# Raw-Bass Mamba block plus ternary FFN with post-layernorms: five hand-synchronised engine programs over 16 sequences

A Trainium2 kernel in raw Bass, reviewed for correctness before it was run.

## The reference

~~~python
import numpy as np
import jax
import jax.numpy as jnp
def _softmax(x, axis=-1):
    return jax.nn.softmax(x, axis=axis)
def _gelu(x):
    return jax.nn.gelu(x, approximate=True)
def _silu(x):
    return jax.nn.silu(x)
def _sigmoid(x):
    return jax.nn.sigmoid(x)
def _layernorm(x, axis=-1, eps=1e-05):
    m = jnp.mean(x, axis=axis, keepdims=True)
    v = jnp.var(x, axis=axis, keepdims=True)
    return (x - m) / jnp.sqrt(v + eps)
def _scatter_add(tgt, idx, src, axis=0):
    return tgt.at[idx].add(src)
def _segment_sum(src, seg, n):
    return jax.ops.segment_sum(src, seg, n)
kernel_name = 'mk_seq_postln_d1_jaxref_r4_f0510f'
def setup_inputs(seed: int=0):
    np.random.seed(seed)
    _w = jnp.asarray
    def _L0_attn_setup():
        import jax, jax.numpy as jnp
        import numpy as np
        DIM = 256
        D_STATE = 16
        EXPAND = 2
        D_CONV = 4
        D_INNER = DIM * EXPAND
        DT_RANK = (DIM + 15) // 16
        BATCH = 2
        SEQ = 256
        def _selective_scan(u, delta, A, B, C, D):
            dA = jnp.exp(jnp.einsum('bld,dn->lbdn', delta, A))
            dBu = jnp.einsum('bld,bln,bdl->lbdn', delta, B, u)
            Ct = jnp.transpose(C, (1, 0, 2))
            def step(carry, inp):
                a, bu, c = inp
                carry = a * carry + bu
                y = jnp.einsum('bdn,bn->bd', carry, c)
                return (carry, y)
            x0 = jnp.zeros(dA.shape[1:], dA.dtype)
            _, ys = jax.lax.scan(step, x0, (dA, dBu, Ct))
            y = jnp.transpose(ys, (1, 2, 0))
            return y + u * D[:, None]
        key = jax.random.key(seed)
        ks = jax.random.split(key, 8)
        s = 0.02
        A = jnp.broadcast_to(jnp.arange(1, D_STATE + 1, dtype=jnp.float32), (D_INNER, D_STATE))
        return {'x': jax.random.normal(ks[0], (BATCH, SEQ, DIM), jnp.float32), 'in_w': jax.random.normal(ks[1], (2 * D_INNER, DIM), jnp.float32) * s, 'conv_w': jax.random.normal(ks[2], (D_INNER, 1, D_CONV), jnp.float32) * s, 'conv_b': jnp.zeros((D_INNER,), jnp.float32), 'xproj_w': jax.random.normal(ks[3], (DT_RANK + 2 * D_STATE, D_INNER), jnp.float32) * s, 'dt_w': jax.random.normal(ks[4], (D_INNER, DT_RANK), jnp.float32) * s, 'dt_b': jax.random.normal(ks[5], (D_INNER,), jnp.float32) * s, 'A_log': jnp.log(A), 'D': jnp.ones((D_INNER,), jnp.float32), 'out_w': jax.random.normal(ks[6], (DIM, D_INNER), jnp.float32) * s}
    _L0_attn_in = _L0_attn_setup()
    def _L0_ffn_setup():
        import jax, jax.numpy as jnp
        import numpy as np
        D_IN, D_HID = (256, 1024)
        def _ternary(key, shape):
            return jax.random.randint(key, shape, -1, 2).astype(jnp.float32)
        def _tlin(x, w, s):
            return jnp.einsum('bsi,oi->bso', x, w) * s
        key = jax.random.key(seed)
        ks = jax.random.split(key, 12)
        inv = lambda fan: 1.0 / np.sqrt(fan).astype(np.float32)
        return {'x': jax.random.normal(ks[0], (4, 512, D_IN), dtype=jnp.float32), 'w1_w': _ternary(ks[1], (D_HID, D_IN)), 'w1_s': jax.random.uniform(ks[2], (D_HID,), dtype=jnp.float32) * inv(D_IN), 'w2_w': _ternary(ks[3], (D_HID, D_IN)), 'w2_s': jax.random.uniform(ks[4], (D_HID,), dtype=jnp.float32) * inv(D_IN), 'h1_w': _ternary(ks[5], (D_HID, D_HID)), 'h1_s': jax.random.uniform(ks[6], (D_HID,), dtype=jnp.float32) * inv(D_HID), 'h2_w': _ternary(ks[7], (D_HID, D_HID)), 'h2_s': jax.random.uniform(ks[8], (D_HID,), dtype=jnp.float32) * inv(D_HID), 'w3_w': _ternary(ks[9], (D_IN, D_HID)), 'w3_s': jax.random.uniform(ks[10], (D_IN,), dtype=jnp.float32) * inv(D_HID)}
    _L0_ffn_in = _L0_ffn_setup()
    _d = {'L0_attn_x': _L0_attn_in['x'], 'L0_attn_in_w': _L0_attn_in['in_w'], 'L0_attn_conv_w': _L0_attn_in['conv_w'], 'L0_attn_conv_b': _L0_attn_in['conv_b'], 'L0_attn_xproj_w': _L0_attn_in['xproj_w'], 'L0_attn_dt_w': _L0_attn_in['dt_w'], 'L0_attn_dt_b': _L0_attn_in['dt_b'], 'L0_attn_A_log': _L0_attn_in['A_log'], 'L0_attn_D': _L0_attn_in['D'], 'L0_attn_out_w': _L0_attn_in['out_w'], 'L0_ffn_w1_w': _L0_ffn_in['w1_w'], 'L0_ffn_w1_s': _L0_ffn_in['w1_s'], 'L0_ffn_w2_w': _L0_ffn_in['w2_w'], 'L0_ffn_w2_s': _L0_ffn_in['w2_s'], 'L0_ffn_h1_w': _L0_ffn_in['h1_w'], 'L0_ffn_h1_s': _L0_ffn_in['h1_s'], 'L0_ffn_h2_w': _L0_ffn_in['h2_w'], 'L0_ffn_h2_s': _L0_ffn_in['h2_s'], 'L0_ffn_w3_w': _L0_ffn_in['w3_w'], 'L0_ffn_w3_s': _L0_ffn_in['w3_s']}
    _x0 = _d['L0_attn_x']
    _d['L0_attn_x'] = jax.random.normal(jax.random.fold_in(jax.random.key(seed), 1), (16, 512, 256), dtype=_x0.dtype)
    del _x0
    return _d
def reference(L0_attn_x, L0_attn_in_w, L0_attn_conv_w, L0_attn_conv_b, L0_attn_xproj_w, L0_attn_dt_w, L0_attn_dt_b, L0_attn_A_log, L0_attn_D, L0_attn_out_w, L0_ffn_w1_w, L0_ffn_w1_s, L0_ffn_w2_w, L0_ffn_w2_s, L0_ffn_h1_w, L0_ffn_h1_s, L0_ffn_h2_w, L0_ffn_h2_s, L0_ffn_w3_w, L0_ffn_w3_s):
    def _L0_attn_ref(x, in_w, conv_w, conv_b, xproj_w, dt_w, dt_b, A_log, D, out_w):
        import jax, jax.numpy as jnp
        import numpy as np
        DIM = 256
        D_STATE = 16
        EXPAND = 2
        D_CONV = 4
        D_INNER = DIM * EXPAND
        DT_RANK = (DIM + 15) // 16
        BATCH = 2
        SEQ = 256
        def _selective_scan(u, delta, A, B, C, D):
            dA = jnp.exp(jnp.einsum('bld,dn->lbdn', delta, A))
            dBu = jnp.einsum('bld,bln,bdl->lbdn', delta, B, u)
            Ct = jnp.transpose(C, (1, 0, 2))
            def step(carry, inp):
                a, bu, c = inp
                carry = a * carry + bu
                y = jnp.einsum('bdn,bn->bd', carry, c)
                return (carry, y)
            x0 = jnp.zeros(dA.shape[1:], dA.dtype)
            _, ys = jax.lax.scan(step, x0, (dA, dBu, Ct))
            y = jnp.transpose(ys, (1, 2, 0))
            return y + u * D[:, None]
        b, l, d = x.shape
        xr = x @ in_w.T
        xx, res = jnp.split(xr, 2, axis=-1)
        xx = jnp.transpose(xx, (0, 2, 1))
        xx = jax.lax.conv_general_dilated(xx, conv_w, window_strides=(1,), padding=[(D_CONV - 1, 0)], dimension_numbers=('NCH', 'OIH', 'NCH'), feature_group_count=D_INNER) + conv_b[None, :, None]
        xx = jax.nn.silu(xx)
        A = -jnp.exp(A_log)
        x_dbl = jnp.einsum('bdl,kd->blk', xx, xproj_w)
        delta, B, C = jnp.split(x_dbl, [DT_RANK, DT_RANK + D_STATE], axis=-1)
        delta = jax.nn.softplus(delta @ dt_w.T + dt_b)
        y = _selective_scan(xx, delta, A, B, C, D)
        y = y * jax.nn.silu(jnp.transpose(res, (0, 2, 1)))
        return jnp.transpose(y, (0, 2, 1)) @ out_w.T
    def _L0_ffn_ref(x, w1_w, w1_s, w2_w, w2_s, h1_w, h1_s, h2_w, h2_s, w3_w, w3_s):
        import jax, jax.numpy as jnp
        import numpy as np
        D_IN, D_HID = (256, 1024)
        def _ternary(key, shape):
            return jax.random.randint(key, shape, -1, 2).astype(jnp.float32)
        def _tlin(x, w, s):
            return jnp.einsum('bsi,oi->bso', x, w) * s
        h = jax.nn.silu(_tlin(x, w1_w, w1_s)) * _tlin(x, w2_w, w2_s)
        h = jax.nn.gelu(_tlin(h, h1_w, h1_s), approximate=False)
        h = jax.nn.gelu(_tlin(h, h2_w, h2_s), approximate=False)
        return _tlin(h, w3_w, w3_s)
    x = L0_attn_x
    x = _layernorm(x + _L0_attn_ref(x, L0_attn_in_w, L0_attn_conv_w, L0_attn_conv_b, L0_attn_xproj_w, L0_attn_dt_w, L0_attn_dt_b, L0_attn_A_log, L0_attn_D, L0_attn_out_w), axis=-1)
    x = _layernorm(x + _L0_ffn_ref(x, L0_ffn_w1_w, L0_ffn_w1_s, L0_ffn_w2_w, L0_ffn_w2_s, L0_ffn_h1_w, L0_ffn_h1_s, L0_ffn_h2_w, L0_ffn_h2_s, L0_ffn_w3_w, L0_ffn_w3_s), axis=-1)
    return x
_drawn_inputs = setup_inputs
def setup_inputs(seed=0):
    import zlib
    import numpy as np
    out = dict(_drawn_inputs(seed))
    spreads = {'L0_attn_conv_b': (0.0, 0.8), 'L0_attn_D': (1.0, 0.6)}
    factors = {'L0_attn_in_w': 8.0,
     'L0_attn_conv_w': 8.0,
     'L0_attn_xproj_w': 8.0,
     'L0_attn_dt_w': 8.0,
     'L0_attn_dt_b': 8.0,
     'L0_attn_A_log': 8.0,
     'L0_attn_out_w': 8.0,
     'L0_ffn_w1_w': 8.0,
     'L0_ffn_w1_s': 8.0,
     'L0_ffn_w2_w': 8.0,
     'L0_ffn_w2_s': 8.0,
     'L0_ffn_h1_w': 8.0,
     'L0_ffn_h1_s': 8.0,
     'L0_ffn_h2_w': 8.0,
     'L0_ffn_h2_s': 8.0,
     'L0_ffn_w3_w': 8.0,
     'L0_ffn_w3_s': 8.0}
    for name, (base, spread) in spreads.items():
        noise = np.random.default_rng([zlib.crc32(name.encode()), seed]).standard_normal(out[name].shape)
        drawn = base * np.exp(spread * noise) if base else spread * noise
        out[name] = jnp.asarray(drawn.astype(out[name].dtype))
    for name, factor in factors.items():
        out[name] = (out[name] * factor).astype(out[name].dtype)
    return out
~~~

## The kernel

A first version; none has passed the check yet.

The kernel computes a selective-scan attention layer and a gated three-layer FFN, each followed by a residual layernorm. It pipelines the FFN of sequence b-1 under the scan of sequence b. FFN weights are split once into rounded float32r high and low parts in DRAM, and a runtime flag skips the low part when every residual is zero. Four PSUM banks serve the attention jobs in rotation and four serve the FFN. All ordering uses monotone semaphores whose targets are computed from the loop variable.

~~~python
from contextlib import ExitStack
import concourse.bass as bass
from concourse import mybir
F32 = mybir.dt.float32
F32R = mybir.dt.float32r
I32 = mybir.dt.int32
ALU = mybir.AluOpType
ACT = mybir.ActivationFunctionType
P = 128
BATCH, SEQ, DIM = 16, 512, 256
INNER, STATES, RANK, TAPS, HIDDEN = 512, 16, 16, 4, 1024
KD = DIM // P
DC = INNER // P
HC = HIDDEN // P
TT = SEQ // P
TILES = STATES * DC
DBL = RANK + 2 * STATES
EPS = 1e-5
C_CONV, C_CONVB, C_D, C_DTB, C_ALOG = 0, TAPS, TAPS + 1, TAPS + 2, TAPS + 3
CHAN = TAPS + 3 + STATES
L1_SLOTS, W3_SLOTS = HC // 2, 2
SLOTS = L1_SLOTS + 2 * HC + W3_SLOTS
SLOT_COLS = HC * P
RING = 4
BANKS = 4
J_XT, J_XX, J_DBL, J_RES, J_DT = 0, 2, 6, 7, 11
J_TILE = 15
J_OUT = J_TILE + TILES
J_X1T = J_OUT + 2
ATTN_JOBS = J_X1T + KD
FRONT_JOBS = J_TILE
TAIL_JOBS = 2 + KD
BC_RING = 4
WORK = 6
LEAD = 3
X32 = 4
GELU_PHASE = 4
GELU_AT = [32, 40, 50, 58]
L1_AT = 3
def build(nc, x, in_wT, chan, xproj_wT, dt_wT, out_wT, ffn_w, ffn_s, w3_s, ident_in, out):
    bc_dram = nc.dram_tensor("bc_rows", [BATCH, 2 * STATES, SEQ], F32, kind="Internal").ap()
    w_dram = nc.dram_tensor("split_weights", [2, SLOTS, P, SLOT_COLS], F32, kind="Internal").ap()
    with ExitStack() as ctx:
        def sb(name, shape, dt=F32):
            return ctx.enter_context(nc.sbuf_tensor(name, shape, dt))
        def sem(name):
            return ctx.enter_context(nc.semaphore(name))
        ident = sb("ident", [P, P])
        inw = sb("inw", [P, KD, 2 * INNER])
        outw = sb("outw", [P, DC, DIM])
        xprojw = sb("xprojw", [P, DC, DBL])
        dtw = sb("dtw", [RANK, INNER])
        ch = sb("ch", [P, DC, CHAN])
        fs = sb("fs", [P, 4, HC])
        w3s = sb("w3s", [P, DIM])
        conv_half = sb("conv_half", [P, DC, TAPS + 1])
        a_neg = sb("a_neg", [P, DC, STATES])
        s1_half = sb("s1_half", [P, HC])
        s12_half = sb("s12_half", [P, HC])
        minus_half = sb("minus_half", [P, TT])
        eps = sb("eps", [P, TT])
        ones = sb("ones", [P, 1])
        low_sums = sb("low_sums", [P, SLOTS])
        low_sum = sb("low_sum", [P, 1])
        low_flag = sb("low_flag", [1, 1])
        xt = sb("xt", [P, TT, DIM])
        xT = sb("xT", [P, KD, SEQ])
        u = sb("u", [P, DC, SEQ])
        v = sb("v", [P, DC, SEQ])
        delta = sb("delta", [P, DC, SEQ])
        y = sb("y", [P, DC, SEQ])
        xdbl = sb("xdbl", [DBL, SEQ])
        bc = sb("bc", [P, BC_RING, 2, SEQ])
        work = sb("work", [P, WORK, SEQ])
        ring = sb("ring", [P, RING, SLOT_COLS], F32R)
        x1 = sb("x1", [P, TT, DIM])
        x1T_hi = sb("x1T_hi", [P, KD, SEQ], F32R)
        x1T_lo = sb("x1T_lo", [P, KD, SEQ], F32R)
        ha_hi = sb("ha_hi", [P, HC, SEQ], F32R)
        ha_lo = sb("ha_lo", [P, HC, SEQ], F32R)
        hb_hi = sb("hb_hi", [P, HC, SEQ], F32R)
        hb_lo = sb("hb_lo", [P, HC, SEQ], F32R)
        gate = sb("gate", [P, 2, SEQ])
        x32 = sb("x32", [P, X32, SEQ])
        out_st = sb("out_st", [P, TT, DIM])
        stats = sb("stats", [P, TT, 6])
        stats_seen = sb("stats_seen", [P, 1])
        mv = sb("mv", [P, TT, 2])
        var_eps = sb("var_eps", [P, TT])
        rstd = sb("rstd", [P, TT])
        raw = work[:, 0:4, :].rearrange("p (s a) l -> p s (a l)", s=2)
        split_hi = ha_hi[:, 0:4, :].rearrange("p (s a) l -> p s (a l)", s=2)
        split_lo = ha_lo[:, 0:4, :].rearrange("p (s a) l -> p s (a l)", s=2)
        sp_w = work[:, 0:DC, :]
        apsum = [ctx.enter_context(nc.psum_tensor(f"apsum{i}", [P, SEQ], F32)) for i in range(BANKS)]
        fpsum = [ctx.enter_context(nc.psum_tensor(f"fpsum{i}", [P, SEQ], F32)) for i in range(BANKS)]
        const_loaded = sem("const_loaded")
        raw_loaded = [sem(f"raw_loaded{i}") for i in range(2)]
        split_stored = [sem(f"split_stored{i}") for i in range(2)]
        x_loaded = sem("x_loaded")
        bc_stored = sem("bc_stored")
        bc_loaded = [sem(f"bc_loaded{i}") for i in range(BC_RING)]
        ring_loaded = [sem(f"ring_loaded{i}") for i in range(RING)]
        out_stored = sem("out_stored")
        const_dve = sem("const_dve")
        const_exp = sem("const_exp")
        const_pool = sem("const_pool")
        split_hi_done = sem("split_hi_done")
        split_lo_done = sem("split_lo_done")
        split_sum_done = sem("split_sum_done")
        low_summed = sem("low_summed")
        low_total = sem("low_total")
        flag_ready = sem("flag_ready")
        pe_front = sem("pe_front")
        pe_tail = sem("pe_tail")
        pe_l1 = sem("pe_l1")
        pe_hid = sem("pe_hid")
        pe_w3 = sem("pe_w3")
        xT_ready = sem("xT_ready")
        conv_base = sem("conv_base")
        conv_taps = sem("conv_taps")
        u_tanh = sem("u_tanh")
        u_ready = sem("u_ready")
        v_tanh = sem("v_tanh")
        v_ready = sem("v_ready")
        xdbl_ready = sem("xdbl_ready")
        dt_ready = sem("dt_ready")
        act_softplus = sem("act_softplus")
        dve_softplus = sem("dve_softplus")
        y_init = sem("y_init")
        du_ready = sem("du_ready")
        dA_ready = sem("dA_ready")
        dBu_ready = sem("dBu_ready")
        scan_done = sem("scan_done")
        hC_done = sem("hC_done")
        y_added = sem("y_added")
        y_gated = sem("y_gated")
        z_ready = sem("z_ready")
        ln_stats = sem("ln_stats")
        ln_aggr = sem("ln_aggr")
        ln_eps = sem("ln_eps")
        ln_rstd = sem("ln_rstd")
        x1_ready = sem("x1_ready")
        x1_hi = sem("x1_hi")
        x1_lo = sem("x1_lo")
        l1_tanh = sem("l1_tanh")
        l1_gate = sem("l1_gate")
        l1_x32 = sem("l1_x32")
        gelu_x32 = sem("gelu_x32")
        ffn_hi = sem("ffn_hi")
        ffn_lo = sem("ffn_lo")
        w3_scaled = sem("w3_scaled")
        z2_ready = sem("z2_ready")
        out_ready = sem("out_ready")
        block = ctx.enter_context(nc.Block())
        CONST_LOADS, CONST_DVE = 8, 7
        def wait_attn_bank(eng, job, b):
            if job < BANKS:
                prev, row = {0: J_OUT + 1, 1: J_X1T, 2: J_X1T + 1, 3: J_OUT}[job], b - 1
            else:
                prev, row = job - BANKS, b
            if isinstance(row, int) and row < 0:
                return
            if prev < J_XX:
                eng.wait_ge(xT_ready, row * KD + (prev + 1))
            elif prev < J_DBL:
                eng.wait_ge(conv_taps, row * (DC * (TAPS - 1)) + (DC * (TAPS - 2) + prev - J_XX + 1))
            elif prev < J_RES:
                eng.wait_ge(xdbl_ready, row + 1)
            elif prev < J_DT:
                eng.wait_ge(v_ready, row * DC + (prev - J_RES + 1))
            elif prev < J_TILE:
                eng.wait_ge(dt_ready, row * DC + (prev - J_DT + 1))
            elif prev < J_OUT:
                eng.wait_ge(hC_done, row * TILES + (prev - J_TILE + 1))
            elif prev < J_X1T:
                eng.wait_ge(z_ready, row * 2 + (prev - J_OUT + 1))
            else:
                eng.wait_ge(x1_lo, row * KD + (prev - J_X1T + 1))
        @block.sync
        def _(sp):
            for dst, src in ((ident[:], ident_in), (inw[:], in_wT), (ch[:], chan), (xprojw[:], xproj_wT),
                             (dtw[:], dt_wT), (outw[:], out_wT), (fs[:], ffn_s),
                             (w3s[:], w3_s.partition_broadcast(P))):
                sp.dma_start(dst, src).then_inc(const_loaded, 16)
            sp.dma_start(xt[:], x[0]).then_inc(x_loaded, 16)
            for s in range(2):
                sp.dma_start(raw[:, s, :], ffn_w[s]).then_inc(raw_loaded[s], 16)
            def store_parts(i, s):
                sp.wait_ge(split_lo_done, 2 * i + (s + 1))
                sp.dma_start(w_dram[0, 2 * i + s], split_hi[:, s, :].bitcast(F32)).then_inc(split_stored[s], 16)
                sp.dma_start(w_dram[1, 2 * i + s], split_lo[:, s, :].bitcast(F32)).then_inc(split_stored[s], 16)
            with sp.Fori(0, SLOTS // 2 - 1) as i:
                for s in range(2):
                    store_parts(i, s)
                    sp.wait_ge(split_sum_done, 2 * i + (s + 1))
                    sp.dma_start(raw[:, s, :], ffn_w[2 * i + (s + 2)]).then_inc(raw_loaded[s], 16)
            for s in range(2):
                store_parts(SLOTS // 2 - 1, s)
            for s in range(2):
                sp.wait_ge(split_stored[s], 16 * SLOTS)
            sp.wait_ge(flag_ready, 1)
            general = sp.value_load(low_flag[0:1, 0:1].bitcast(I32))
            def store_bc(b):
                sp.wait_ge(xdbl_ready, b + 1)
                sp.dma_start(bc_dram[b], xdbl[RANK:DBL, :]).then_inc(bc_stored, 16)
            def load_weights(f, entries, parts):
                for e in entries:
                    if e >= RING:
                        slot = (e - RING) // parts
                        if slot < L1_SLOTS:
                            sp.wait_ge(pe_l1, f * 2 * HC + 4 * (slot + 1))
                        elif slot < L1_SLOTS + 2 * HC:
                            sp.wait_ge(pe_hid, f * 2 * HC + (slot - L1_SLOTS + 1))
                        else:
                            sp.wait_ge(pe_w3, f * 2 + 2)
                    sp.dma_start(ring[:, e % RING, :].bitcast(F32),
                                 w_dram[e % parts, e // parts]).then_inc(ring_loaded[e % RING], 16)
            def store_out(f):
                sp.wait_ge(out_ready, f * TT + TT)
                sp.dma_start(out[f], out_st[:]).then_inc(out_stored, 16)
            def program(parts):
                with sp.Fori(1, BATCH) as b:
                    sp.wait_ge(x1_ready, b * TT)
                    sp.dma_start(xt[:], x[b]).then_inc(x_loaded, 16)
                    load_weights(b - 1, range(RING), parts)
                    store_bc(b)
                    load_weights(b - 1, range(RING, SLOTS * parts), parts)
                    store_out(b - 1)
                sp.wait_ge(x1_ready, BATCH * TT)
                load_weights(BATCH - 1, range(SLOTS * parts), parts)
                store_out(BATCH - 1)
            store_bc(0)
            with sp.If(general > 0):
                program(2)
            with sp.Else():
                program(1)
            sp.wait_ge(out_stored, 16 * BATCH)
            sp.wait_ge(bc_stored, 16 * BATCH)
        @block.tensor
        def _(pe):
            pe.wait_ge(const_loaded, 16 * CONST_LOADS)
            pe.wait_ge(const_dve, CONST_DVE)
            pe.wait_ge(low_summed, 1)
            nc.tensor.matmul(fpsum[0][0:1, 0:1], low_sum[:], ones[:], start=True, stop=True).then_inc(low_total, 1)
            pe.wait_ge(flag_ready, 1)
            general = pe.value_load(low_flag[0:1, 0:1].bitcast(I32))
            def front(b):
                pe.wait_ge(x_loaded, b * 16 + 16)
                for k in range(KD):
                    wait_attn_bank(pe, J_XT + k, b)
                    for t in range(TT):
                        mm = nc.tensor.transpose(apsum[(J_XT + k) % BANKS][:, t * P:(t + 1) * P],
                                                 xt[:, t, k * P:(k + 1) * P], ident[:])
                    mm.then_inc(pe_front, 1)
                pe.wait_ge(xT_ready, b * KD + KD)
                def in_proj(job, col):
                    wait_attn_bank(pe, job, b)
                    for k in range(KD):
                        mm = nc.tensor.matmul(apsum[job % BANKS][:], inw[:, k, col * P:(col + 1) * P], xT[:, k, :],
                                              start=(k == 0), stop=(k == KD - 1))
                    mm.then_inc(pe_front, 1)
                for c in range(DC):
                    in_proj(J_XX + c, c)
                wait_attn_bank(pe, J_DBL, b)
                pe.wait_ge(u_ready, b * DC + DC)
                for c in range(DC):
                    mm = nc.tensor.matmul(apsum[J_DBL % BANKS][0:DBL, :], xprojw[:, c, :], u[:, c, :],
                                          start=(c == 0), stop=(c == DC - 1))
                mm.then_inc(pe_front, 1)
                for c in range(DC):
                    in_proj(J_RES + c, DC + c)
                pe.wait_ge(xdbl_ready, b + 1)
                for c in range(DC):
                    wait_attn_bank(pe, J_DT + c, b)
                    nc.tensor.matmul(apsum[(J_DT + c) % BANKS][:], dtw[:, c * P:(c + 1) * P], xdbl[0:RANK, :],
                                     start=True, stop=True).then_inc(pe_front, 1)
            def tail(b):
                pe.wait_ge(y_gated, b + 1)
                for i in range(2):
                    wait_attn_bank(pe, J_OUT + i, b)
                    for h in range(2):
                        t = 2 * i + h
                        for c in range(DC):
                            mm = nc.tensor.matmul(apsum[(J_OUT + i) % BANKS][:, h * DIM:(h + 1) * DIM],
                                                  y[:, c, t * P:(t + 1) * P], outw[:, c, :],
                                                  start=(c == 0), stop=(c == DC - 1))
                    mm.then_inc(pe_tail, 1)
                pe.wait_ge(x1_ready, b * TT + TT)
                for k in range(KD):
                    wait_attn_bank(pe, J_X1T + k, b)
                    for t in range(TT):
                        mm = nc.tensor.transpose(apsum[(J_X1T + k) % BANKS][:, t * P:(t + 1) * P],
                                                 x1[:, t, k * P:(k + 1) * P], ident[:])
                    mm.then_inc(pe_tail, 1)
            def wait_ring(f, slot, parts):
                for e in range(slot * parts, (slot + 1) * parts):
                    loads = len(range(e % RING, SLOTS * parts, RING))
                    pe.wait_ge(ring_loaded[e % RING], f * (16 * loads) + 16 * (e // RING + 1))
            def ffn(f, parts):
                pe.wait_ge(x1_lo, f * KD + KD)
                for slot in range(L1_SLOTS):
                    wait_ring(f, slot, parts)
                    for q in range(4):
                        job = 4 * slot + q
                        if job >= BANKS:
                            if job % 2:
                                pe.wait_ge(l1_x32, f * HC + (job - BANKS) // 2 + 1)
                            else:
                                pe.wait_ge(l1_gate, f * HC + (job - BANKS) // 2 + 1)
                        steps = [(p, k, a) for p in range(parts) for k in range(KD) for a in (x1T_hi, x1T_lo)]
                        for n, (p, k, a) in enumerate(steps):
                            w = ring[:, (slot * parts + p) % RING, (q * KD + k) * P:(q * KD + k + 1) * P]
                            mm = nc.tensor.matmul(fpsum[job % BANKS][:], w, a[:, k, :],
                                                  start=(n == 0), stop=(n == len(steps) - 1))
                        mm.then_inc(pe_l1, 1)
                for i in range(2 * HC):
                    src_hi, src_lo = (ha_hi, ha_lo) if i < HC else (hb_hi, hb_lo)
                    if i % HC == 0:
                        pe.wait_ge(ffn_lo, f * (3 * HC) + HC * (1 + i // HC))
                    slot = L1_SLOTS + i
                    wait_ring(f, slot, parts)
                    job = 2 * HC + i
                    if i < BANKS:
                        if job % 2:
                            pe.wait_ge(l1_x32, f * HC + (job - BANKS) // 2 + 1)
                        else:
                            pe.wait_ge(l1_gate, f * HC + (job - BANKS) // 2 + 1)
                    else:
                        pe.wait_ge(gelu_x32, f * (2 * HC) + (i - BANKS + 1))
                    steps = [(p, k, a) for p in range(parts) for k in range(HC) for a in (src_hi, src_lo)]
                    for n, (p, k, a) in enumerate(steps):
                        w = ring[:, (slot * parts + p) % RING, k * P:(k + 1) * P]
                        mm = nc.tensor.matmul(fpsum[job % BANKS][:], w, a[:, k, :],
                                              start=(n == 0), stop=(n == len(steps) - 1))
                    mm.then_inc(pe_hid, 1)
                pe.wait_ge(ffn_lo, f * (3 * HC) + 3 * HC)
                for h in range(W3_SLOTS):
                    wait_ring(f, L1_SLOTS + 2 * HC + h, parts)
                for i in range(2):
                    job = 4 * HC + i
                    pe.wait_ge(gelu_x32, f * (2 * HC) + (2 * HC - BANKS + i + 1))
                    for h in range(2):
                        t = 2 * i + h
                        steps = [(p, k, a) for p in range(parts) for k in range(HC) for a in (ha_hi, ha_lo)]
                        for n, (p, k, a) in enumerate(steps):
                            slot = L1_SLOTS + 2 * HC + k // 4
                            w = ring[:, (slot * parts + p) % RING, (k % 4) * DIM:(k % 4 + 1) * DIM]
                            mm = nc.tensor.matmul(fpsum[job % BANKS][:, h * DIM:(h + 1) * DIM],
                                                  a[:, k, t * P:(t + 1) * P], w,
                                                  start=(n == 0), stop=(n == len(steps) - 1))
                    mm.then_inc(pe_w3, 1)
            def program(parts):
                with pe.Fori(1, BATCH) as b:
                    front(b)
                    ffn(b - 1, parts)
                    tail(b)
                ffn(BATCH - 1, parts)
            front(0)
            tail(0)
            with pe.If(general > 0):
                program(2)
            with pe.Else():
                program(1)
        @block.scalar
        def _(act):
            act.wait_ge(const_loaded, 16 * CONST_LOADS)
            nc.scalar.activation(a_neg[:], ch[:, :, C_ALOG:], ACT.Exp).then_inc(const_exp, 1)
            def split_slot(i, s):
                act.wait_ge(raw_loaded[s], 16 * i + 16)
                nc.scalar.activation(split_hi[:, s, :], raw[:, s, :], ACT.Copy).then_inc(split_hi_done, 1)
                act.wait_ge(split_lo_done, 2 * i + (s + 1))
                nc.scalar.activation(raw[:, s, :], split_lo[:, s, :].bitcast(F32), ACT.Abs,
                                     accum_out=low_sums[:, bass.ds(2 * i + s, 1)]).then_inc(split_sum_done, 1)
            for s in range(2):
                split_slot(0, s)
            with act.Fori(1, SLOTS // 2) as i:
                for s in range(2):
                    act.wait_ge(split_stored[s], 32 * i)
                    split_slot(i, s)
            def load_bc(b, n):
                if not (isinstance(b, int) and b == 0 and n < BC_RING):
                    last = (n - BC_RING + 1) * DC
                    act.wait_ge(hC_done, b * TILES + last)
                act.dma_start(bc[:, n % BC_RING], bc_dram[b].rearrange("(r n) l -> n r l", n=STATES)[n]
                              .partition_broadcast(P)).then_inc(bc_loaded[n % BC_RING], 16)
            def front(b):
                for k in range(KD):
                    act.wait_ge(pe_front, b * FRONT_JOBS + (J_XT + k + 1))
                    nc.scalar.activation(xT[:, k, :], apsum[(J_XT + k) % BANKS][:], ACT.Copy).then_inc(xT_ready, 1)
                for c in range(DC):
                    act.wait_ge(pe_front, b * FRONT_JOBS + (J_XX + c + 1))
                    nc.scalar.activation(u[:, c, :], apsum[(J_XX + c) % BANKS][:], ACT.Identity,
                                         bias=conv_half[:, c, TAPS:], scale=conv_half[:, c, TAPS - 1:TAPS]
                                         ).then_inc(conv_base, 1)
                for c in range(DC):
                    act.wait_ge(conv_taps, b * (DC * (TAPS - 1)) + (DC * (TAPS - 2) + c + 1))
                    nc.scalar.activation(delta[:, c, :], u[:, c, :], ACT.Tanh).then_inc(u_tanh, 1)
                act.wait_ge(pe_front, b * FRONT_JOBS + (J_DBL + 1))
                nc.scalar.activation(xdbl[:], apsum[J_DBL % BANKS][0:DBL, :], ACT.Copy).then_inc(xdbl_ready, 1)
                for c in range(DC):
                    act.wait_ge(pe_front, b * FRONT_JOBS + (J_RES + c + 1))
                    nc.scalar.activation(v[:, c, :], apsum[(J_RES + c) % BANKS][:], ACT.Tanh).then_inc(v_tanh, 1)
                act.wait_ge(bc_stored, b * 16 + 16)
                for n in range(BC_RING):
                    load_bc(b, n)
                act.wait_ge(dt_ready, b * DC + DC)
                nc.scalar.activation(y[:], delta[:], ACT.Abs).then_inc(act_softplus, 1)
                act.wait_ge(act_softplus, b * 3 + 1)
                nc.scalar.activation(y[:], y[:], ACT.Exp, scale=-1.0).then_inc(act_softplus, 1)
                act.wait_ge(dve_softplus, b * 4 + 2)
                nc.scalar.activation(sp_w, sp_w, ACT.Ln).then_inc(act_softplus, 1)
                act.wait_ge(dve_softplus, b * 4 + 3)
                for c in range(DC):
                    nc.scalar.activation(y[:, c, :], u[:, c, :], ACT.Copy, scale=ch[:, c, C_D:C_D + 1]
                                         ).then_inc(y_init, 1)
            def exp_tile(b, s):
                n, c = s // DC, s % DC
                wait_attn_bank(act, J_TILE + s, b)
                nc.scalar.activation(apsum[(J_TILE + s) % BANKS][:], delta[:, c, :], ACT.Exp,
                                     scale=a_neg[:, c, n:n + 1]).then_inc(dA_ready, 1)
                if n + 2 >= BC_RING and n + 2 < STATES and c == DC - 1:
                    load_bc(b, n + 2)
            def l1_gate_tanh(f, o):
                act.wait_ge(pe_l1, f * 2 * HC + (2 * o + 1))
                if o >= 2:
                    act.wait_ge(l1_x32, f * HC + (o - 1))
                nc.scalar.activation(gate[:, o % 2, :], fpsum[2 * o % BANKS][:], ACT.Tanh,
                                     scale=s1_half[:, o:o + 1]).then_inc(l1_tanh, 1)
            def l1_split_hi(f, o):
                act.wait_ge(l1_x32, f * HC + (o + 1))
                nc.scalar.activation(ha_hi[:, o, :], x32[:, o % X32, :], ACT.Copy).then_inc(ffn_hi, 1)
            def gelu_phase(f, g):
                for i in range(g * GELU_PHASE, (g + 1) * GELU_PHASE):
                    act.wait_ge(pe_hid, f * 2 * HC + (i + 1))
                    act.wait_ge(ffn_lo, f * (3 * HC) + (HC + i - X32 + 1))
                    nc.scalar.activation(x32[:, (HC + i) % X32, :], fpsum[(2 * HC + i) % BANKS][:], ACT.Gelu,
                                         scale=fs[:, 2 + i // HC, i % HC:i % HC + 1]).then_inc(gelu_x32, 1)
                for i in range(g * GELU_PHASE, (g + 1) * GELU_PHASE):
                    act.wait_ge(gelu_x32, f * 2 * HC + (i + 1))
                    if i == HC:
                        act.wait_ge(pe_hid, f * 2 * HC + HC)
                    dst = hb_hi if i < HC else ha_hi
                    nc.scalar.activation(dst[:, i % HC, :], x32[:, (HC + i) % X32, :], ACT.Copy).then_inc(ffn_hi, 1)
            def tail(b):
                for k in range(KD):
                    act.wait_ge(pe_tail, b * TAIL_JOBS + (2 + k + 1))
                    nc.scalar.activation(x1T_hi[:, k, :], apsum[(J_X1T + k) % BANKS][:], ACT.Copy).then_inc(x1_hi, 1)
            def between(f, s):
                o2 = s - L1_AT
                if 0 <= o2 < 2 * HC and o2 % 2 == 0:
                    l1_gate_tanh(f, o2 // 2)
                o2 = s - L1_AT - 4
                if 0 <= o2 < 2 * HC and o2 % 2 == 0:
                    l1_split_hi(f, o2 // 2)
                if s in GELU_AT:
                    gelu_phase(f, GELU_AT.index(s))
            act.wait_ge(const_dve, CONST_DVE)
            front(0)
            act.wait_ge(dve_softplus, 4)
            for s in range(TILES):
                exp_tile(0, s)
            tail(0)
            with act.Fori(1, BATCH) as b:
                front(b)
                act.wait_ge(dve_softplus, b * 4 + 4)
                for s in range(TILES):
                    between(b - 1, s)
                    exp_tile(b, s)
                tail(b)
            for s in range(TILES):
                between(BATCH - 1, s)
        @block.vector
        def _(dve):
            dve.wait_ge(const_loaded, 16 * CONST_LOADS)
            nc.vector.memset(ones[:], 1.0).then_inc(const_dve, 1)
            nc.vector.memset(eps[:], EPS).then_inc(const_dve, 1)
            nc.vector.memset(minus_half[:], -0.5).then_inc(const_dve, 1)
            nc.vector.tensor_scalar(conv_half[:], ch[:, :, 0:TAPS + 1], 0.5, None, ALU.mult).then_inc(const_dve, 1)
            nc.vector.tensor_scalar(inw[:, :, INNER:], inw[:, :, INNER:], 0.5, None, ALU.mult).then_inc(const_dve, 1)
            nc.vector.tensor_scalar(s1_half[:], fs[:, 0, :], 0.5, None, ALU.mult).then_inc(const_dve, 1)
            dve.wait_ge(const_exp, 1)
            nc.vector.tensor_scalar(a_neg[:], a_neg[:], -1.0, None, ALU.mult).then_inc(const_dve, 1)
            dve.wait_ge(const_dve, CONST_DVE)
            nc.vector.tensor_tensor(s12_half[:], s1_half[:], fs[:, 1, :], ALU.mult).then_inc(const_pool, 1)
            with dve.Fori(0, SLOTS // 2) as i:
                for s in range(2):
                    dve.wait_ge(split_hi_done, 2 * i + (s + 1))
                    nc.vector.tensor_tensor(split_lo[:, s, :], raw[:, s, :], split_hi[:, s, :].bitcast(F32),
                                            ALU.subtract).then_inc(split_lo_done, 1)
            dve.wait_ge(split_sum_done, SLOTS)
            nc.vector.tensor_reduce(low_sum[:], low_sums[:], mybir.AxisListType.X, ALU.add).then_inc(low_summed, 1)
            dve.wait_ge(low_total, 1)
            nc.vector.tensor_copy(low_flag[:], fpsum[0][0:1, 0:1]).then_inc(flag_ready, 1)
            def front(b):
                for n, tap in enumerate(range(TAPS - 2, -1, -1)):
                    back = TAPS - 1 - tap
                    for c in range(DC):
                        if n == 0:
                            dve.wait_ge(conv_base, b * DC + (c + 1))
                        else:
                            dve.wait_ge(conv_taps, b * (DC * (TAPS - 1)) + (DC * (n - 1) + c + 1))
                        nc.vector.scalar_tensor_tensor(
                            out=u[:, c, back:], in0=apsum[(J_XX + c) % BANKS][:, 0:SEQ - back],
                            scalar=conv_half[:, c, tap:tap + 1], in1=u[:, c, back:],
                            op0=ALU.mult, op1=ALU.add).then_inc(conv_taps, 1)
                for c in range(DC):
                    dve.wait_ge(u_tanh, b * DC + (c + 1))
                    nc.vector.scalar_tensor_tensor(out=u[:, c, :], in0=delta[:, c, :], scalar=1.0, in1=u[:, c, :],
                                                   op0=ALU.add, op1=ALU.mult).then_inc(u_ready, 1)
                for c in range(DC):
                    dve.wait_ge(v_tanh, b * DC + (c + 1))
                    nc.vector.scalar_tensor_tensor(out=v[:, c, :], in0=v[:, c, :], scalar=1.0,
                                                   in1=apsum[(J_RES + c) % BANKS][:],
                                                   op0=ALU.add, op1=ALU.mult).then_inc(v_ready, 1)
                for c in range(DC):
                    dve.wait_ge(pe_front, b * FRONT_JOBS + (J_DT + c + 1))
                    nc.vector.tensor_scalar(delta[:, c, :], apsum[(J_DT + c) % BANKS][:], ch[:, c, C_DTB:C_DTB + 1],
                                            None, ALU.add).then_inc(dt_ready, 1)
                dve.wait_ge(act_softplus, b * 3 + 2)
                nc.vector.tensor_scalar(sp_w, y[:], 1.0, None, ALU.add).then_inc(dve_softplus, 1)
                dve.wait_ge(dve_softplus, b * 4 + 1)
                nc.vector.scalar_tensor_tensor(out=y[:], in0=sp_w, scalar=1.0, in1=y[:],
                                               op0=ALU.subtract, op1=ALU.subtract).then_inc(dve_softplus, 1)
                dve.wait_ge(dve_softplus, b * 4 + 2)
                nc.vector.scalar_tensor_tensor(out=delta[:], in0=delta[:], scalar=0.0, in1=y[:],
                                               op0=ALU.max, op1=ALU.subtract).then_inc(dve_softplus, 1)
                dve.wait_ge(dve_softplus, b * 4 + 3)
                dve.wait_ge(act_softplus, b * 3 + 3)
                nc.vector.tensor_tensor(delta[:], delta[:], sp_w, ALU.add).then_inc(dve_softplus, 1)
                dve.wait_ge(dve_softplus, b * 4 + 4)
                dve.wait_ge(y_init, b * DC + DC)
                nc.vector.tensor_tensor(u[:], u[:], delta[:], ALU.mult).then_inc(du_ready, 1)
            def scan_tile(b, s):
                bank = apsum[(J_TILE + s) % BANKS]
                dve.wait_ge(dA_ready, b * TILES + (s + 1))
                dve.wait_ge(dBu_ready, b * TILES + (s + 1))
                nc.vector.tensor_tensor_scan(bank[:], bank[:], work[:, s % WORK, :], 0.0,
                                             ALU.mult, ALU.add).then_inc(scan_done, 1)
            def c_tile(b, s):
                n = s // DC
                dve.wait_ge(scan_done, b * TILES + (s + 1))
                nc.vector.tensor_tensor(work[:, s % WORK, :], apsum[(J_TILE + s) % BANKS][:],
                                        bc[:, n % BC_RING, 1, :], ALU.mult).then_inc(hC_done, 1)
            def l1_tile(f, o):
                dve.wait_ge(l1_tanh, f * HC + (o + 1))
                nc.vector.scalar_tensor_tensor(out=gate[:, o % 2, :], in0=gate[:, o % 2, :], scalar=1.0,
                                               in1=fpsum[2 * o % BANKS][:], op0=ALU.add, op1=ALU.mult
                                               ).then_inc(l1_gate, 1)
                dve.wait_ge(l1_gate, f * HC + (o + 1))
                dve.wait_ge(pe_l1, f * 2 * HC + (2 * o + 2))
                if o >= X32:
                    dve.wait_ge(ffn_lo, f * (3 * HC) + (o - X32 + 1))
                nc.vector.scalar_tensor_tensor(out=x32[:, o % X32, :], in0=gate[:, o % 2, :],
                                               scalar=s12_half[:, o:o + 1], in1=fpsum[(2 * o + 1) % BANKS][:],
                                               op0=ALU.mult, op1=ALU.mult).then_inc(l1_x32, 1)
            def layernorm(src, dst, seq, ready, done):
                for t in range(TT):
                    dve.wait_ge(ready[0], ready[1][t])
                    nc.vector.bn_stats(stats[:, t, :], src[:, t, :]).then_inc(ln_stats, 1)
                dve.wait_ge(ln_stats, seq * TT + TT)
                nc.vector.tensor_copy(stats_seen[:], stats[:, TT - 1, 0:1])
                for t in range(TT):
                    nc.vector.bn_aggr(mv[:, t, :], stats[:, t, :]).then_inc(ln_aggr, 1)
                dve.wait_ge(ln_rstd, seq + 1)
                for t in range(TT):
                    nc.vector.tensor_scalar(dst[:, t, :], src[:, t, :], mv[:, t, 0:1], rstd[:, t:t + 1],
                                            ALU.subtract, ALU.mult).then_inc(done, 1)
            def ffn_end(f, seq):
                for i in range(2):
                    dve.wait_ge(pe_w3, f * 2 + (i + 1))
                    if not (isinstance(f, int) and f == 0):
                        dve.wait_ge(out_stored, f * 16)
                    nc.vector.tensor_tensor(out_st[:, 2 * i:2 * i + 2, :],
                                            fpsum[(4 * HC + i) % BANKS][:].rearrange("p (t d) -> p t d", t=2),
                                            w3s[:].unsqueeze(1).to_broadcast([P, 2, DIM]), ALU.mult
                                            ).then_inc(w3_scaled, 1)
                for i in range(2):
                    dve.wait_ge(w3_scaled, f * 2 + (i + 1))
                    nc.vector.tensor_tensor(out_st[:, 2 * i:2 * i + 2, :], out_st[:, 2 * i:2 * i + 2, :],
                                            x1[:, 2 * i:2 * i + 2, :], ALU.add).then_inc(z2_ready, 1)
                layernorm(out_st, out_st, seq, (z2_ready, [f * 2 + (t // 2 + 1) for t in range(TT)]), out_ready)
            def tail(b, seq):
                dve.wait_ge(y_added, b * TILES + TILES)
                nc.vector.tensor_tensor(y[:], y[:], v[:], ALU.mult).then_inc(y_gated, 1)
                for i in range(2):
                    dve.wait_ge(pe_tail, b * TAIL_JOBS + (i + 1))
                    nc.vector.tensor_tensor(xt[:, 2 * i:2 * i + 2, :],
                                            apsum[(J_OUT + i) % BANKS][:].rearrange("p (t d) -> p t d", t=2),
                                            xt[:, 2 * i:2 * i + 2, :], ALU.add).then_inc(z_ready, 1)
                layernorm(xt, x1, seq, (z_ready, [b * 2 + (t // 2 + 1) for t in range(TT)]), x1_ready)
                for k in range(KD):
                    dve.wait_ge(x1_hi, b * KD + (k + 1))
                    nc.vector.tensor_tensor(x1T_lo[:, k, :], apsum[(J_X1T + k) % BANKS][:],
                                            x1T_hi[:, k, :].bitcast(F32), ALU.subtract).then_inc(x1_lo, 1)
            def between(f, s):
                o2 = s - L1_AT
                if 0 <= o2 < 2 * HC and o2 % 2 == 0:
                    l1_tile(f, o2 // 2)
            front(0)
            for s in range(TILES + 1):
                if s < TILES:
                    scan_tile(0, s)
                if s >= 1:
                    c_tile(0, s - 1)
            tail(0, 0)
            with dve.Fori(1, BATCH) as b:
                front(b)
                for s in range(TILES + 1):
                    if s < TILES:
                        scan_tile(b, s)
                    if s >= 1:
                        c_tile(b, s - 1)
                    between(b - 1, s)
                ffn_end(b - 1, 2 * b - 1)
                tail(b, 2 * b)
            for s in range(TILES):
                between(BATCH - 1, s)
            ffn_end(BATCH - 1, 2 * BATCH - 1)
        @block.gpsimd
        def _(pool):
            pool.wait_ge(const_dve, CONST_DVE)
            def b_tile(b, s):
                n, c = s // DC, s % DC
                if c == 0:
                    pool.wait_ge(bc_loaded[n % BC_RING],
                                 b * (16 * STATES // BC_RING) + 16 * (n // BC_RING + 1))
                if s >= WORK:
                    pool.wait_ge(y_added, b * TILES + (s - WORK + 1))
                nc.gpsimd.tensor_tensor(work[:, s % WORK, :], u[:, c, :], bc[:, n % BC_RING, 0, :],
                                        ALU.mult).then_inc(dBu_ready, 1)
            def y_tile(b, s):
                c = s % DC
                pool.wait_ge(hC_done, b * TILES + (s + 1))
                if s >= DC:
                    pool.wait_ge(y_added, b * TILES + (s - DC + 1))
                nc.gpsimd.tensor_tensor(y[:, c, :], y[:, c, :], work[:, s % WORK, :], ALU.add).then_inc(y_added, 1)
            def split_lo_tile(f, i):
                pool.wait_ge(ffn_hi, f * (3 * HC) + (i + 1))
                hi, lo = (hb_hi, hb_lo) if HC <= i < 2 * HC else (ha_hi, ha_lo)
                nc.gpsimd.tensor_tensor(lo[:, i % HC, :], x32[:, i % X32, :], hi[:, i % HC, :].bitcast(F32),
                                        ALU.subtract).then_inc(ffn_lo, 1)
            def rstd_of(seq):
                pool.wait_ge(ln_aggr, seq * TT + TT)
                nc.gpsimd.tensor_tensor(var_eps[:], mv[:, :, 1], eps[:], ALU.add).then_inc(ln_eps, 1)
                pool.wait_ge(ln_eps, seq + 1)
                nc.gpsimd.tensor_tensor(rstd[:], var_eps[:], minus_half[:], ALU.pow).then_inc(ln_rstd, 1)
            def between(f, s):
                o2 = s - L1_AT - 4
                if 0 <= o2 < 2 * HC and o2 % 2 == 0:
                    split_lo_tile(f, o2 // 2)
                for g, at in enumerate(GELU_AT):
                    k = s - (at - GELU_PHASE + 1)
                    if 0 <= k < GELU_PHASE:
                        split_lo_tile(f, HC + g * GELU_PHASE + k)
            def scan_of(b, f):
                pool.wait_ge(du_ready, b + 1)
                for s in range(TILES + LEAD):
                    if s < TILES:
                        b_tile(b, s)
                    if s >= LEAD:
                        if f is not None:
                            between(f, s - LEAD)
                        y_tile(b, s - LEAD)
            scan_of(0, None)
            rstd_of(0)
            with pool.Fori(1, BATCH) as b:
                scan_of(b, b - 1)
                rstd_of(2 * b - 1)
                rstd_of(2 * b)
            for s in range(TILES):
                between(BATCH - 1, s)
            rstd_of(2 * BATCH - 1)
def kernel(L0_attn_x, L0_attn_in_w, L0_attn_conv_w, L0_attn_conv_b, L0_attn_xproj_w, L0_attn_dt_w, L0_attn_dt_b,
           L0_attn_A_log, L0_attn_D, L0_attn_out_w, L0_ffn_w1_w, L0_ffn_w1_s, L0_ffn_w2_w, L0_ffn_w2_s,
           L0_ffn_h1_w, L0_ffn_h1_s, L0_ffn_h2_w, L0_ffn_h2_s, L0_ffn_w3_w, L0_ffn_w3_s):
    import numpy as np
    import concourse.bacc as bacc
    from concourse.bass_utils import run_bass_kernel_spmd
    def ktiles(wT):
        return wT.reshape(-1, P, wT.shape[1]).transpose(1, 0, 2)
    def channels(a):
        return a.reshape(-1, P, a.shape[1]).transpose(1, 0, 2)
    A = np.asarray
    chan = np.concatenate([channels(A(L0_attn_conv_w)[:, 0, :])]
                          + [channels(A(a)[:, None]) for a in (L0_attn_conv_b, L0_attn_D, L0_attn_dt_b)]
                          + [channels(A(L0_attn_A_log))], axis=2)
    w1, w2, h1, h2, w3 = (ktiles(A(w).T) for w in (L0_ffn_w1_w, L0_ffn_w2_w, L0_ffn_h1_w, L0_ffn_h2_w, L0_ffn_w3_w))
    slots = []
    for s in range(L1_SLOTS):
        tiles = [w[:, :, o * P:(o + 1) * P] for o in (2 * s, 2 * s + 1) for w in (w1, w2)]
        slots.append(np.concatenate(tiles, axis=1).reshape(P, SLOT_COLS))
    for w in (h1, h2):
        slots += [w[:, :, o * P:(o + 1) * P].reshape(P, SLOT_COLS) for o in range(HC)]
    slots += [w3[:, 4 * h:4 * h + 4, :].reshape(P, SLOT_COLS) for h in range(W3_SLOTS)]
    scales = np.concatenate([channels(A(s)[:, None]).transpose(0, 2, 1)
                             for s in (L0_ffn_w1_s, L0_ffn_w2_s, L0_ffn_h1_s, L0_ffn_h2_s)], axis=1)
    arrays = {
        "x_tok": A(L0_attn_x).reshape(BATCH, TT, P, DIM).transpose(0, 2, 1, 3),
        "in_wT": ktiles(A(L0_attn_in_w).T),
        "chan": chan,
        "xproj_wT": ktiles(A(L0_attn_xproj_w).T),
        "dt_wT": A(L0_attn_dt_w).T,
        "out_wT": ktiles(A(L0_attn_out_w).T),
        "ffn_w": np.stack(slots),
        "ffn_s": scales,
        "w3_s": A(L0_ffn_w3_s),
        "identity": np.eye(P, dtype=np.float32),
    }
    arrays = {n: np.ascontiguousarray(a) for n, a in arrays.items()}
    nc = bacc.Bacc("TRN2", target_bir_lowering=False, num_devices=1)
    args = [nc.dram_tensor(n, list(a.shape), mybir.dt.from_np(a.dtype), kind="ExternalInput").ap()
            for n, a in arrays.items()]
    out = nc.dram_tensor("out_tok", [BATCH, P, TT, DIM], F32, kind="ExternalOutput").ap()
    build(nc, *args, out)
    r = run_bass_kernel_spmd(nc, [arrays], core_ids=[0])
    return r.results[0]["out_tok"].transpose(0, 2, 1, 3).reshape(BATCH, SEQ, DIM)
~~~

## The check

The check is the build for the chip, then a run in the instruction-level simulator with its race detector on. The run must end, and the outputs must be finite and agree with the reference within bounds. The ways it can end:

A. it passes
B. a data race: two accesses to the same memory (SBUF, PSUM or DRAM) that nothing orders, a PSUM bank conflict among them
C. a semaphore race: a wait that different increments can meet, or an increment or clear that is not ordered with a wait and can change what the wait sees
D. deadlock or hang: instructions wait on each other for ever, whether the build finds the cycle, the simulator stops, or the run times out
E. NaN or inf turns up in an output or on the way
F. wrong values: finite, but they differ from the reference by more than the check allows
G. a read of memory that was never written or still holds another tile's data, or an access out of bounds
H. the build refuses the kernel: no space, an operand or instruction that the hardware rules do not allow, or a check of the builder such as low-precision accumulation
I. the chip stops the program with an error

## The review, before the run

**Attention banks.** There are 83 jobs per sequence, so the rotation does not close modulo 4. The table `{0: J_OUT + 1, 1: J_X1T, 2: J_X1T + 1, 3: J_OUT}` must therefore hold: 79→bank 3, 80→0, 81→1, 82→2. It does.
- Each wait names the last reader. For `J_XX + c` it is `conv_taps` 8+c+1 of 12, for `J_RES` it is `v_ready`, and for tiles it is `hC_done` s-3.
- ACT and DVE reads of one bank are serialised by `conv_base`, `v_tanh` and `x1_hi`.

**FFN banks.** Jobs 0–15, 16–31 and 32–33 keep `job % 4` aligned.
- An even L1 bank waits `l1_gate`, and an odd one waits `l1_x32`.
- Hidden i<4 needs counts 7, 7, 8, 8, which the formula gives.
- W3 waits `gelu_x32` 13 and 14.
- The next sequence's first four jobs follow `x1_lo`, which DVE reaches only after `ffn_end`.
- Two column groups in one bank run one after the other, so the second `start` does no harm. The Trainium skill's PSUM page says it clears bits, not data.

**SBUF reuse.**
- `work`: a slot is rewritten after `y_added` s-5, and `c_tile` follows `scan_done`. Its `sp_w` use ends before `du_ready`, and its `raw` use ends at `split_sum_done` 22.
- `bc`: `last` is -12 at n=0, so the wait lands on state 12 of the previous sequence, the correct owner.
- `x32`: gelu i waits `ffn_lo` i+5, which covers index 8+i-4.
- `ha`: W3 inputs overwrite it after `pe_hid` 8. The next sequence's L1 writes follow `pe_w3` through DVE.
- `split_hi` and `split_lo`: the last stores are awaited only by SP, but ACT inherits that order through `bc_stored`.
- `xt` reloads after `x1_ready` b*4, and `out_st` is rewritten after `out_stored`.

**DMA counts.**
- With parts=1, ring slots take 6, 6, 5 and 5 loads per sequence, which `loads` reproduces.
- `split_stored` reaches 11×32 = 352 = 16×22.
- No DMA semaphore is tested at a partial total with a later load in flight.

**Deadlock.** The tightest point is Pool at scan position 29. It waits `ffn_hi` 9, which ACT produces before tile 32.
- ACT gets there because exp 31 needs only `hC_done` 28, and Pool has already issued `b_tile` up to 32.
- `bc` state 8 was requested at tile 27.
- Gelu phases at 40, 50 and 58 repeat this with the same slack. Phase 1 needs `ffn_lo` 12, which Pool reaches at position 32.
- The drain passes with f=15 keep the same order.

**Same-engine reads.** Most DVE and ACT dependencies have an explicit or transitive wait. `s12_half` signals `const_pool`, which nobody waits on; many later DVE self-waits precede its first use. `stats_seen` is write-only.

**Layout and space.** Host tiles match the slices: `(q * KD + k) * P`, `k * P`, `(k % 4) * DIM`. SBUF totals about 200,100 bytes per partition, below the roughly 208 KiB the skill's SBUF page gives as usable. PSUM uses all 8 banks. No DVE instruction takes two PSUM tensors.

**Numerics.**
- Half-scaled tanh gives silu for conv, gate and L1.
- The softplus uses max(x,0), Ln and a rounding correction.
- `a_neg` reaches about -4.3e9, so exp underflows cleanly to 0.
- FFN values stay near 1e7, and their variance is finite.
- Ternary weights times 8 split exactly, so the flag selects `program(1)`. High and low activations keep near-fp32 accuracy.

**Least trust.** The builder's acceptance of unusual forms: float32r `ring` filled by DMA through `.bitcast(F32)`, `ALU.pow` in a Pool `tensor_tensor`, `ACT.Copy` with a per-partition scale, and positional `tensor_reduce` arguments. The code alone does not settle these. The synchronisation shows no open hole.

Chances: A 0.58, B 0.09, C 0.04, D 0.05, E 0.02, F 0.07, G 0.02, H 0.12, I 0.01.

Forecast: A

## The result

The version passed the check.

## Why

The only run shown is the check itself, and it passed. No earlier version and no run with a part left out is shown, so the reasons below come from the code.

**Attention banks.** Each sequence has 83 jobs on four banks, so sequences do not line up modulo 4. The table `{0: J_OUT + 1, 1: J_X1T, 2: J_X1T + 1, 3: J_OUT}` carries the last owner over. Jobs 79 to 82 use banks 3, 0, 1 and 2, which matches it.

The waits for jobs 1 and 2 carry real weight. The next `xt` load waits for `x1_ready`, not for `x1_lo`. ACT and DVE may then still be reading the transposed `x1` in banks 1 and 2. Without the `x1_lo` wait, PE could write those banks under them, a data race.

**Ring reloads without a wait.** `load_weights(b - 1, range(RING), parts)` fills the first four entries with no PE wait. The line `sp.wait_ge(x1_ready, b * TT)` covers them. DVE reaches that tail only after `ffn_end` of the FFN pass before, which waited for `pe_w3`, the last reader of the ring.

**SP's order.** `store_bc(b)` stands between the first four loads and the rest. Suppose it came last, with `parts` equal to 1:
- In SP's code, entry 5 would come before the store. It waits for `pe_l1` at 8 within the sequence.
- In PE's code, job 4 waits for `l1_gate` 1. That needs ACT's tanh at tile 3.
- In ACT's code, that tanh comes after `act.wait_ge(bc_stored, b * 16 + 16)`, which only SP's later store satisfies.

SP, PE, DVE and ACT would wait for ever. This variant was not run.

**Pool's lead.** `b_tile` s waits for `y_added` at s-5. With `LEAD = 3` Pool has already issued s-3 `y_tile` instructions. With a lead of 6, `b_tile` 6 would wait for `y_added` 1 while `y_tile` 0 comes after it in Pool's own code. That variant was not run.

**Gelu phases.**
- In Pool's code, `split_lo_tile` 8 comes in `between(f, 29)`, after `b_tile` 32. It waits for `ffn_hi` 9.
- In ACT's code, the phase that raises `ffn_hi` to 9 comes after `exp_tile` 31, which needs `hC_done` 28.
- In DVE's code, `c_tile` 27 comes after `scan_tile` 28, so `b_tile` 28 must exist. It does, with four tiles to spare.

The other phases use the same offset.

**Shared scratch.** `raw` and `sp_w` lie in `work`, and the split parts lie in `ha_hi` and `ha_lo`. The waits on `split_sum_done`, `split_stored` and `bc_stored` separate the weight split from the later uses. `y_init` precedes `du_ready`, so `u` is read for the D term before it is multiplied by `delta`.

**Numbers.** Halved weights and tanh give silu exactly in form. `y[:]` holds `(sp_w - 1) - e`, the rounding error of 1+e, so softplus keeps small values.

**Not settled.** The weights are -8, 0 or 8, so by the code the residual sum is zero and `program(1)` is taken. `program(2)` was then not run, and the pass says nothing of its waits or values. The pass does not show which waits are needed and which are spare. The margin to the error bound is not shown.

## On a chip

The Trainium skill's page "ScalarE: Activation LUTs" reports Exp measured as off by up to 165 units in the last place on trn2, and this kernel uses Exp, Ln, Tanh and Gelu throughout. No chip run is shown, so the margin, the timing and the `program(2)` branch are all untested there.

## The review in hindsight

The forecast was right. The deciding step was counting jobs 79 to 82 against the wait table and then following Pool and ACT through the gelu phase at tile 32. Those are the places where a wrong number would have raced or hung.

The deadlock argument has a real gap: it never walks SP's program. It does not mention that `store_bc(b)` must come before the ring loads from entry 5 on, with `parts` equal to 1. It also does not say why the first four ring loads need no wait of their own. Both hold, but they were left unstated, and a wrong order in the first would hang as described above.

The step "exp 31 needs only `hC_done` 28" leaves unsaid that DVE runs `scan_tile` 28 before `c_tile` 27, so `b_tile` 28 is needed too. The conclusion stands, since Pool had issued tile 32.

The place given least trust was the builder's acceptance of unusual forms. It was named as unsettled from the code, and the build accepted them.

The review noted that the flag selects `program(1)`, but did not draw the consequence that `program(2)` would go unproved.

## What to carry to other kernels

When several engines run long hand-ordered programs, check the issue order inside each one, including the engine that issues the DMAs. A transfer that others need must not stand behind a wait on work that needs it. Where a ring of banks does not divide the job count, write out the last owner of each bank across the loop edge. A branch chosen by the data is tested only on the side the input takes.
